# A change to a kernel

A Trainium2 kernel in raw Bass. Each change is traced through the code before it is run; then its result is given, and at the end why.

## The inputs

From the reference program:

~~~python
kernel_name = 'mk_adj_resnorm_d2_adj_r2_2bbd15'
~~~

The reference program's inputs, by name, type and shape:

~~~text
x: float32 [16, 512, 256]
adj: int32 [16, 512, 512]
L0_gnn_attn_w: float32 [3, 512]
L0_gnn_attn_b: float32 [3]
L0_gnn_W1: float32 [3, 256, 1024]
L0_gnn_b1: float32 [3, 1024]
L0_gnn_W2: float32 [3, 1024, 256]
L0_gnn_b2: float32 [3, 256]
L0_gnn_g1: float32 [3, 256]
L0_gnn_beta1: float32 [3, 256]
L0_gnn_g2: float32 [3, 256]
L0_gnn_beta2: float32 [3, 256]
L1_gnn_W_proj: float32 [256, 256]
L1_gnn_W_att: float32 [8, 64]
L1_gnn_b_att: float32 [8]
~~~

## The kernel

This version passes the check below. Parts that the changes do not touch are left out, as marked.

~~~python
from collections import defaultdict
from contextlib import ExitStack
import concourse.bass as bass
from concourse import mybir
F32 = mybir.dt.float32
BF16 = mybir.dt.bfloat16
I32 = mybir.dt.int32
ALU = mybir.AluOpType
ACT = mybir.ActivationFunctionType
AX = mybir.AxisListType
P = 128
GRAPHS, N, D = 16, 512, 256
LAYERS, FF, HEADS, HD = 3, 1024, 8, 32
T = N // P
DT = D // P
FT = FF // P
PAIRS = GRAPHS // 2
SLOTS = 2 * LAYERS
EPS = 1e-5
SLOPE = 0.2
BIG = float(2 ** 100)
LEAST = -3.0e38
BANKS = 2
PARTS = 2
# ... lines 25 to 34 stand in the diff
CONSTS = 13
class Counts:
    def __init__(self):
        self.n = defaultdict(int)
    def skip(self, name, k=1):
        self.n[name] += k
# ... lines 41 to 43 left out
    def due(self, name, k=1):
        self.n[name] += k
        return self.n[name] > 0
    def now(self, name):
        return self.n[name]
def unit_of(u):
    return u // SLOTS, u % SLOTS % 2, u % SLOTS // 2
def made(g):
    p, k = g // SLOTS - 1, g % SLOTS
    table = MADE_AT_LAST if p == PAIRS - 2 else MADE_IN_SLOT
    first = 2 * HEADS * p + sum(table[:k])
    return list(range(first, first + table[k])) if p >= 0 else []
def turned(g):
    return made(g - 1) if g else []
# ... lines 58 to 63 stand in the diff
def first_ends(g):
    p, k = g // SLOTS, g % SLOTS
    return 2 * p if k == SLOTS - 1 else 2 * p - 1 if k == 0 and p else None
def build(nc, x, adj, attn_w, attn_b, w1, b1, w2, b2, g1, beta1, g2, beta2, w_proj, w_att, b_att, out,
          scr_n, scr_t):
    ctx = ExitStack()
    with ctx:
        def sb(name, shape, dt=F32):
            return ctx.enter_context(nc.sbuf_tensor(name, shape, dt))
        def pb(name, shape, dt=F32):
            return ctx.enter_context(nc.psum_tensor(name, shape, dt))
# ... lines 75 to 81 left out
        g1_row = sb("g1_row", [P, LAYERS, D])
        g2_row = sb("g2_row", [P, LAYERS, D])
        be2_row = sb("be2_row", [P, LAYERS, D])
# ... lines 85 to 92 stand in the diff
        xs = [sb(f"xs{s}", [P, T, D + 1]) for s in range(2)]
        mask0 = [sb(f"mask0_{s}", [P, T, N], BF16) for s in range(2)]
        mask1 = [sb(f"mask1_{s}", [P, T, N], BF16) for s in range(2)]
# ... lines 96 to 99 left out
        y_att = sb("y_att", [P, T, D])
# ... lines 101 to 104 left out
        prob0 = sb("prob0", [P, T, N])
        prob1 = [sb(f"prob1_{i}", [P, T, N]) for i in range(RING)]
        junk = prob0[:].rearrange("p t (a d) -> p t a d", a=2)
        raw0 = sb("raw0", [P, 2, T])
        col0 = sb("col0", [P, T])
# ... lines 110 to 115 stand in the diff
        up0, low0 = sb("up0", [P, T]), sb("low0", [P, T])
        up1, low1 = sb("up1", [P, RING, T]), sb("low1", [P, RING, T])
# ... lines 118 to 124 left out
        b2_in = prob1[1][:].rearrange("p t n -> p (t n)")[:, 0:LAYERS * D]
        watt_in = prob1[2][:].rearrange("p t n -> p (t n)")[:, 0:2 * D]
        prod = prob1[2][:, 2, 0:D]
# ... lines 128 to 136 stand in the diff
        av1_h = av1[:].rearrange("p (t i k) -> p t i k", t=T, i=SIDE)
        ff1 = [ffn[0], av0[0], av0[1], ffn[1]]
        def xT(graph):
# ... lines 140 to 147 stand in the diff
        s_colT, s_cols = sem("colT"), sem("cols")
        s_xin = [sem("xin0"), sem("xin1")]
# ... lines 150 to 155 stand in the diff
        s_ve, s_rstd, s_shift = sem("ve"), sem("rstd"), [sem("shift0"), sem("shift1")]
        s_hn, s_hT, s_hTe, s_ff1, s_gelu = sem("hn"), sem("hT"), sem("hTe"), sem("ff1"), sem("gelu")
        s_ff2, s_ff2e, s_hmul, s_x = sem("ff2"), sem("ff2e"), sem("hmul"), sem("x")
        s_x1T, s_x1Te, s_proj, s_xpe = sem("x1T"), sem("x1Te"), sem("proj"), sem("xpe")
        s_x1, s_ends, s_out = sem("x1"), sem("ends"), sem("out")
# ... lines 161 to 166 stand in the diff
            return xin[s] if l == 0 else xs[s]
        def rows(table, l):
            return table[:, l, :].unsqueeze(1).broadcast_to([P, T, D])
        def ring(q):
            return prob1[q % RING]
# ... lines 172 to 174 left out
        def _(sp):
            def load_x(graph):
                sp.dma_start(xin[graph % 2][:, :, 0:D], nodes(x, graph)).then_inc(s_xin[graph % 2], 16)
            def load_adj(graph):
                sp.dma_start(adj_sb[:], nodes(adj, graph)).then_inc(s_adj, 16)
            def load_x0(graph):
                sp.dma_start(x0r[:], nodes(x, graph)).then_inc(s_x0, 16)
            def bcast(dst, src):
                sp.dma_start(dst, src.partition_broadcast(P)).then_inc(s_const, 16)
            def column(dst, src):
                sp.dma_start(dst, src).then_inc(s_const, 16)
            def rows_in(src, at, n):
                column(col_rows[at:at + n, :], src.rearrange("l (t p) -> (l t) p", p=P))
            def store_out(graph):
                sp.wait_ge(s_out, graph + 1)
                sp.dma_start(nodes(out, graph), o1[:]).then_inc(s_outst, 16)
# ... lines 191 to 205 left out
            for l in range(LAYERS):
                sp.dma_start(w1_sb[:, l], w1[l].rearrange("(t p) f -> p t f", p=P)).then_inc(s_wts, 16)
                sp.dma_start(w2_sb[:, l], w2[l].rearrange("(t p) f -> p t f", p=P)).then_inc(s_wts, 16)
            load_x(1)
# ... lines 210 to 245 stand in the diff
                pool.wait_ge(s_ve, c("ve"))
                nc.gpsimd.tensor_tensor(rstd[which][:], veps[which][:], mhalf[:], ALU.pow).then_inc(s_rstd, 1)
                if which not in (ATTENDED, RESIDUAL):
                    c.skip("rstd")
                else:
                    pool.wait_ge(s_rstd, c("rstd"))
                    nc.gpsimd.tensor_tensor(shift[which][:], nmean[which][:], rstd[which][:], ALU.mult).then_inc(s_shift[which], 1)
            inverse_deviation(ATTENDED)
# ... lines 254 to 269 stand in the diff
            c = Counts()
            act.wait_ge(s_colT, 1)
            nc.scalar.copy(cols[:], ffn[0][:, 0:COLS]).then_inc(s_cols, 1)
            act.wait_ge(s_cols, 1)
            c.skip("arg", -LINES)
            def straight(q, t):
                if t == 0:
                    act.wait_ge(s_nm, c("nm"))
# ... lines 278 to 284 stand in the diff
                nc.scalar.activation(dst[:, t, :], pT[t % BANKS][:], ACT.Exp).then_inc(s_prob, 1)
            def transposed(dt, l):
                act.wait_ge(s_hT, c("hT"))
                nc.scalar.activation(hT[:, dt, :], av0[dt][:], ACT.Identity, bias=be1_col[:, l, dt:dt + 1],
                                     scale=g1_col[:, l, dt:dt + 1]).then_inc(s_hTe, 1)
            def gelu(l, f):
                act.wait_ge(s_ff1, c("ff1"))
                nc.scalar.activation(G[:, f, :], ff1[f % len(ff1)][:], ACT.Gelu,
                                     bias=b1_col[:, l, f:f + 1]).then_inc(s_gelu, 1)
            def head_rows(q):
                act.wait_ge(s_av1, c("av1"))
                nc.scalar.copy(rows_of(q), av1[0:AT + HD + 1, :]).then_inc(s_oT, 1)
            def normalise(which, src, dst, done):
                act.wait_ge(s_shift[which], c(f"shift{which}"))
                for t in range(T):
                    last = nc.scalar.activation(dst[:, t, 0:D], src[:, t, :], ACT.Identity, bias=shift[which][:, t:t + 1],
                                                scale=rstd[which][:, t:t + 1])
                last.then_inc(done, 1)
            def first_network_out(graph):
                if graph > 1:
                    act.wait_ge(s_ends, graph - 1)
                normalise(RESIDUAL, x0r, l1x[graph % 2], s_x1)
            def state_out(graph, dt):
                act.wait_ge(s_x1T, c("x1T"))
                nc.scalar.copy(xT(graph)[:, dt, :], av1[:]).then_inc(s_x1Te, 1)
            def values_out(graph, t):
                s = graph % 2
# ... lines 312 to 317 stand in the diff
                probabilities(None, t)
            normalise(ATTENDED, y_att, xs[0], s_hn)
            for dt in range(DT):
                transposed(dt, 0)
            for g in range(UNITS):
                p, s, l = unit_of(g)
                _, s2, l2 = unit_of(g + 1)
                new, heads = made(g), turned(g)
                one, two, end = sides(heads)
                att = g + 1 < UNITS
                begin, ends = begun(g), first_ends(g)
                for f in range(FT):
                    if begin is not None:
                        if f < DT:
# ... lines 332 to 337 stand in the diff
                    straight(None, 1)
                if heads:
                    probabilities(heads[0], 0)
                    probabilities(heads[0], 1)
# ... lines 342 to 352 left out
                if ends is not None and ends % 2 == 0:
                    first_network_out(ends)
                if not att:
                    for dt in range(DT):
# ... lines 357 to 362 stand in the diff
                if one is not None and not att:
                    head_rows(one)
                for q in heads[1:2]:
                    for t in range(T):
# ... lines 367 to 375 left out
                for q in heads[2:3]:
                    probabilities(q, 1)
                if att:
                    for dt in range(DT):
                        transposed(dt, l2)
                for q in new[1:2]:
                    for t in range(T):
                        straight(q, t)
                for q in heads[2:3]:
                    probabilities(q, 2)
                    probabilities(q, 3)
# ... lines 387 to 421 stand in the diff
                for t in range(T):
                    last = v.bn_aggr(mv[:, t, :], stats[:, t, :])
                last.then_inc(s_dch, 1)
                dve.wait_ge(s_dch, c("dch"))
# ... lines 426 to 433 left out
            def make_masks(s):
# ... lines 435 to 437 left out
                v.tensor_scalar(mask0[s][:], adj_sb[:], 0.0, -BIG, ALU.is_le, ALU.mult).then_inc(s_dch, 1)
                dve.wait_ge(s_dch, c("dch"))
# ... lines 440 to 442 left out
                dve.wait_ge(s_dch, c("dch"))
# ... lines 444 to 447 left out
                last.then_inc(s_masks, 1)
                dve.wait_ge(s_masks, c("masks"))
                v.tensor_scalar(own[s][:], own[s][:], 0.0, -BIG, ALU.is_le, ALU.mult).then_inc(s_dch, 1)
                dve.wait_ge(s_dch, c("dch"))
            def keep_masks(s):
                v.tensor_copy(mask1[s][:], mask0[s][:]).then_inc(s_dch, 1)
                dve.wait_ge(s_dch, c("dch"))
# ... lines 455 to 458 left out
                dve.wait_ge(s_dch, c("dch"))
            def scores(s, l):
                if l == 0:
                    dve.wait_ge(s_xin[s], c(f"xin{s}", 16))
                for a in range(2):
                    for t in range(T):
                        last = v.tensor_tensor_reduce(out=junk[:, t, a, :], in0=state(s, l)[:, t, 0:D], in1=aw_row[:, l, a, :],
                                                      scale=1.0, scalar=0.0, op0=ALU.mult, op1=ALU.add,
                                                      accum_out=raw0[:, a, t:t + 1])
                last.then_inc(s_st, 1)
# ... lines 469 to 479 stand in the diff
                dve.wait_ge(s_dch, c("dch"))
                v.tensor_tensor(up, s, nm[:], ALU.add)
                v.scalar_tensor_tensor(low, s, SLOPE, nm[:], ALU.mult, ALU.add).then_inc(s_nm, 1)
                dve.wait_ge(s_nm, c("nm"))
            def first_targets(s):
# ... lines 485 to 504 stand in the diff
                    head_targets(q, t)
                head_maxima(q)
# ... lines 507 to 513 stand in the diff
                v.reciprocal(rec0[:, t:t + 1], bank[:, D:D + 1]).then_inc(s_dch, 1)
                dve.wait_ge(s_dch, c("dch"))
                v.scalar_tensor_tensor(y_att[:, t, :], bank[:, 0:D], rec0[:, t:t + 1], state(s, l)[:, t, 0:D], ALU.mult,
                                       ALU.add).then_inc(s_av0e, 1)
# ... lines 518 to 543 left out
            def fed_forward(s, part):
# ... lines 545 to 549 left out
                v.tensor_tensor(y, ffn[part][:].rearrange("p (t d) -> p t d", d=D), y, ALU.add).then_inc(s_ff2e, 1)
            def layer_ends(s, l):
                dve.wait_ge(s_ff2e, c("ff2e", PARTS))
                statistics(FED, xs[s])
                for t in range(T):
                    last = v.scalar_tensor_tensor(xs[s][:, t, 0:D], xs[s][:, t, 0:D], mv[:, t, 0:1], g2_row[:, l, :],
                                                  ALU.subtract, ALU.mult)
                last.then_inc(s_dch, 1)
                dve.wait_ge(s_dch, c("dch"))
                dve.wait_ge(s_rstd, c("rstd"))
                for t in range(T):
                    last = v.scalar_tensor_tensor(xs[s][:, t, 0:D], xs[s][:, t, 0:D], rstd[FED][:, t:t + 1],
                                                  be2_row[:, l, :], ALU.mult, ALU.add)
                last.then_inc(s_x, 1)
                dve.wait_ge(s_x, c("x"))
            def first_network_ends(graph):
                dve.wait_ge(s_x0, 16 * (graph + 1))
                v.tensor_tensor(x0r[:], xs[graph % 2][:, :, 0:D], x0r[:], ALU.add).then_inc(s_dch, 1)
                dve.wait_ge(s_dch, c("dch"))
                statistics(RESIDUAL, x0r)
                c.skip("rstd")
# ... lines 571 to 576 stand in the diff
            def heads_out(q):
                h, graph = q % HEADS, q // HEADS
                dve.wait_ge(s_back, c("back"))
                v.reciprocal(rec[:], av1_h[:, :, :, HD]).then_inc(s_dch, 1)
                dve.wait_ge(s_dch, c("dch"))
                if h == 0 and graph:
                    dve.wait_ge(s_outst, 16 * graph)
                v.tensor_tensor(o1[:, :, h * HD:(h + SIDE) * HD].rearrange("p t (i k) -> p t i k", i=SIDE),
                                av1_h[:, :, :, 0:HD], rec[:].unsqueeze(3).broadcast_to([P, T, SIDE, HD]),
                                ALU.mult).then_inc(s_av1e, 1)
            def ends_with(q):
                return (q + SIDE) % HEADS == 0
            def graph_sum(graph):
                dve.wait_ge(s_av1e, (graph + 1) * HEADS // SIDE)
                v.scalar_tensor_tensor(o1[:], o1[:], 0.0, l1x[graph % 2][:], ALU.max, ALU.add).then_inc(s_ends, 1)
                dve.wait_ge(s_ends, graph + 1)
                statistics(LAST, o1)
            def graph_out():
                dve.wait_ge(s_rstd, c("rstd"))
                for t in range(T):
                    last = v.tensor_scalar(o1[:, t, :], o1[:, t, :], mv[:, t, 0:1], rstd[LAST][:, t:t + 1],
                                           ALU.subtract, ALU.mult)
                last.then_inc(s_out, 1)
            for b in xin + xs:
                v.memset(b[:, :, D:D + 1], 1.0)
# ... lines 602 to 608 stand in the diff
            products = prod.rearrange("p (h k) -> p h k", h=HEADS)
            for dt in range(DT):
                for a in range(2):
                    v.tensor_tensor(products, wp_sb[:, dt, 0:D].rearrange("p (h k) -> p h k", h=HEADS),
                                    watt[:, :, a, :], ALU.mult).then_inc(s_dch, 1)
                    dve.wait_ge(s_dch, c("dch"))
                    v.tensor_reduce(wp_sb[:, dt, D + a * HEADS:D + (a + 1) * HEADS], products, AX.X, ALU.add).then_inc(s_dch, 1)
                    dve.wait_ge(s_dch, c("dch"))
# ... lines 617 to 628 stand in the diff
            for t in range(T):
# ... lines 630 to 632 left out
            held = []
            for g in range(UNITS):
                (p, s, l), (_, s2, l2) = unit_of(g), unit_of(g + 1)
                k = g % SLOTS
                att = g + 1 < UNITS
                new = made(g)
                one, two, end = sides(turned(g))
                begin, ends = begun(g), first_ends(g)
# ... lines 641 to 645 left out
                if att:
# ... lines 647 to 665 stand in the diff
                    attention(s2, l2, *new[1:2])
                for i, q in enumerate(new[:-1]):
# ... lines 668 to 681 left out
                if k >= SLOTS - 2:
                    keep_masks(k - SLOTS + 2)
                    if p < PAIRS - 1:
# ... lines 685 to 722 stand in the diff
        @block.tensor
        def _(pe):
# ... lines 725 to 728 left out
            te = nc.tensor
            c.skip("prob", -BANKS)
            prob_at, arg_at = {}, {}
            at = T
            for g in range(UNITS):
# ... lines 734 to 740 stand in the diff
            spent, opened, turning = [0], [0], [0]
            def spread(row, col):
                for t in range(T):
                    last = te.transpose(row[:, t * P:(t + 1) * P], col[:, t:t + 1].broadcast_to([P, P]), ident[:])
                return last
            def first_target_row():
# ... lines 747 to 758 stand in the diff
                    pe.wait_ge(s_prob, c.now("prob"))
# ... lines 760 to 763 left out
            def attend(s, l, u, t):
# ... lines 765 to 767 left out
                if c.due("av0e"):
                    pe.wait_ge(s_av0e, c.now("av0e"))
# ... lines 770 to 772 left out
                last.then_inc(s_av0, 1)
# ... lines 774 to 780 stand in the diff
                    for i in range(SIDE):
                        last = te.matmul(av1[i * AT:i * AT + HD + 1, :], xp[q // HEADS % 2][:, j, q % HEADS + i, :],
# ... lines 783 to 797 left out
            def first_product(l, f):
                if f == 0:
                    pe.wait_ge(s_hTe, c("hTe", DT))
                if f in (0, len(ff1) - 1):
                    if c.due("ff2e"):
                        pe.wait_ge(s_ff2e, c.now("ff2e"))
# ... lines 804 to 809 left out
            def second_product(l, n):
                t, quarter = n // 4, n % 4
                if n in (0, 3):
# ... lines 813 to 819 stand in the diff
                if at + D == T // PARTS * D and quarter == 3:
                    last.then_inc(s_ff2, 1)
            def state_in(graph, dt):
                if dt == 0:
                    pe.wait_ge(s_x1, graph + 1)
                    if spent[0]:
                        pe.wait_ge(s_av1e, spent[0])
                else:
                    pe.wait_ge(s_x1Te, DT * graph + dt)
                turning[0] += 1
                for t in range(T):
                    last = te.transpose(av1[:, t * P:(t + 1) * P], l1x[graph % 2][:, t, dt * P:(dt + 1) * P], ident[:])
                last.then_inc(s_x1T, 1)
            def project(graph, t):
                if t == 0:
                    pe.wait_ge(s_x1Te, DT * graph + DT)
                    if spent[0]:
                        pe.wait_ge(s_av1e, spent[0])
                    opened[0] += 1
                else:
                    pe.wait_ge(s_xpe, T * graph + t)
                for dt in range(DT):
# ... lines 842 to 847 stand in the diff
                between(0)
                turn(unit, 1, prob0)
# ... lines 850 to 861 stand in the diff
            attention(0, 0, 0, lambda i: None)
            for dt in range(DT):
# ... lines 864 to 866 left out
            pe.wait_ge(s_wts, 16 * 2 * LAYERS)
            for g in range(UNITS):
                (_, s, l), (_, s2, l2) = unit_of(g), unit_of(g + 1)
                new, heads = made(g), turned(g)
                one, two, end = sides(heads)
# ... lines 872 to 881 stand in the diff
                        second_product(l, 4 + dt)
                    for t in range(T):
# ... lines 884 to 895 stand in the diff
                for t in range(T):
                    for q in heads[:1]:
                        if t == 2:
                            second_product(l, t)
# ... lines 900 to 907 stand in the diff
                    last_graph_begins()
                if one is not None:
                    attend_heads(one)
                for t in range(T):
                    for q in heads[1:2]:
                        turn(q, t, ring(q))
                    if att or t >= DT:
# ... lines 915 to 924 stand in the diff
                    second_product(l, 10 + t)
                    if t == 0 and two is not None:
                        attend_heads(two)
                    if t == 1 and att:
                        for dt in range(DT):
# ... lines 930 to 961 stand in the diff
_INS = ["x", "adj", "L0_gnn_attn_w", "L0_gnn_attn_b", "L0_gnn_W1", "L0_gnn_b1", "L0_gnn_W2", "L0_gnn_b2",
# ... lines 963 to 979 left out
~~~

## The check

Each version is built for the chip and then run in the instruction-level simulator with its race detector on. The run must end, and the outputs must be finite and agree with the reference within bounds. A version can fail by a data race, a semaphore race, a deadlock, NaN or inf, wrong values, a read of memory that it has not written, or a refusal by the build. The simulator fills memory that was never written with NaN and refuses most reads of bytes that still belong to an earlier tile.

## Change 1, to the kernel above

~~~diff
--- before.py
+++ after.py
@@ -25,10 +25,11 @@
 SIDE = 2
 AT = P // SIDE
 RING = 6
-LINES = 4
+LINES = 3
+ROWS = 2
 UNITS = PAIRS * SLOTS
 MADE_IN_SLOT = [3, 3, 3, 3, 2, 2]
-MADE_AT_LAST = [3, 3, 3, 4, 3, 0]
+MADE_AT_LAST = [3, 3, 3, 3, 3, 1]
 LAST_HEADS = (PAIRS - 1) * 2 * HEADS
 ATTENDED, RESIDUAL, FED, LAST = range(4)
 COLS = LAYERS * (2 * DT + FT)
@@ -58,6 +59,9 @@
 def sides(heads):
     ends = [h - 1 if h % SIDE else None for h in heads] + 4 * [None]
     return ends[0], ends[1], ends[2] if ends[2] is not None else ends[3]
+def ended(g):
+    spent = [two for two in sides(turned(g - 1)) if two is not None and (two + SIDE) % HEADS == 0] if g else []
+    return spent[0] // HEADS if spent else None
 def begun(g):
     p, k = g // SLOTS - 1, g % SLOTS
     return None if p < 0 else {0: 2 * p, 2: 2 * p + 1}.get(k)
@@ -85,8 +89,8 @@
         aw_row = sb("aw_row", [P, LAYERS, 2, D])
         ab_row = sb("ab_row", [P, LAYERS])
         ba_row = sb("ba_row", [P, HEADS])
-        bias = sb("bias", [P, LAYERS, D], BF16)
-        ones_b = sb("ones_b", [P, P], BF16)
+        bias = sb("bias", [P, D], BF16)
+        select = sb("select", [P, LAYERS], BF16)
         ident = sb("ident", [P, P])
         mhalf = sb("mhalf", [P, T])
         xin = [sb(f"xin{s}", [P, T, D + 1]) for s in range(2)]
@@ -110,6 +114,7 @@
         raw1 = [sb(f"raw1_{s}", [P, T, 2 * HEADS]) for s in range(2)]
         s1 = [sb(f"s1_{s}", [P, T, HEADS]) for s in range(2)]
         line = sb("line", [P, LINES, N])
+        trow1 = sb("trow1", [P, ROWS, N])
         mx = sb("mx", [P, T])
         zneg = sb("zneg", [P, T])
         nm = sb("nm", [P, T])
@@ -128,9 +133,8 @@
         col_rows = prob1[3][0:COLS, 0, 0:P]
         piece = [prob1[4][:].rearrange("p t n -> p (t n)")[:, i * LAYERS * D // 2:(i + 1) * LAYERS * D // 2].bitcast(BF16)
                  for i in range(3)]
-        bias_flat = bias[:].rearrange("p l d -> p (l d)")
         ffn = [pb(f"ffn{i}", [P, N]) for i in range(BANKS)]
-        trow = pb("trow", [P, N])
+        trow0 = pb("trow", [P, N])
         pT = [pb(f"pT{i}", [P, N]) for i in range(BANKS)]
         av0 = [pb(f"av0_{i}", [P, N]) for i in range(BANKS)]
         av1 = pb("av1", [P, N])
@@ -140,8 +144,14 @@
             h = graph * HEADS
             if graph == GRAPHS - 1:
                 return hT
-            free = h - 1 if graph % 2 else h + 1 if graph == GRAPHS - 2 else h + 3
-            return ring(free)[:, 0:DT, :]
+            return ring(room(graph))[:, 0:DT, :]
+        def targets_of(graph):
+            if graph == GRAPHS - 1:
+                return y_att[0:HEADS, 0:DT, :].rearrange("p t n -> p (t n)")
+            return ring(room(graph))[0:HEADS, DT, :]
+        def room(graph):
+            h = graph * HEADS
+            return h - 1 if graph % 2 else h + 1 if graph == GRAPHS - 2 else h + 3
         def sem(name):
             return ctx.enter_context(nc.semaphore(name))
         s_const, s_wts, s_setup, s_init, s_idn = sem("const"), sem("wts"), sem("setup"), sem("init"), sem("idn")
@@ -150,6 +160,8 @@
         s_x0, s_adj, s_outst = sem("x0"), sem("adj"), sem("outst")
         s_masks = sem("masks")
         s_st, s_trow, s_mt, s_nm = sem("st"), sem("trow"), sem("mt"), sem("nm")
+        s_rowsT, s_rows, s_rowst, s_mt1 = sem("rowsT"), sem("rows"), sem("rowst"), sem("mt1")
+        s_trow1 = [sem(f"trow1_{i}") for i in range(ROWS)]
         s_line, s_arg, s_pt, s_prob = sem("line"), sem("arg"), sem("pt"), sem("prob")
         s_av0, s_av0e = sem("av0"), sem("av0e")
         s_av1, s_oT, s_back, s_av1e = sem("av1"), sem("oT"), sem("back"), sem("av1e")
@@ -161,6 +173,7 @@
         s_dch = sem("dch")
         s_passed = sem("passed")
         block = ctx.enter_context(nc.Block())
+        rows_dram = nc.dram_tensor("rows_dram", (GRAPHS, HEADS, N), F32, kind="Internal").ap()
         def nodes(dram, graph):
             return dram.rearrange("g (t p) d -> g p t d", p=P)[graph]
         def state(s, l):
@@ -210,36 +223,67 @@
             sp.wait_ge(s_masks, 1)
             load_adj(1)
             load_x0(0)
-            for p in range(PAIRS):
+            def store_rows(graph):
+                sp.wait_ge(s_rows, graph + 1)
+                sp.dma_start(rows_dram[graph], targets_of(graph)).then_inc(s_rowst, 16)
+                sp.wait_ge(s_rowst, 16 * (graph + 1))
+            def load_row(q):
+                if q >= ROWS:
+                    sp.wait_ge(s_mt1, q - ROWS + 1)
+                sp.dma_start(trow1[:, q % ROWS, :],
+                             rows_dram[q // HEADS, q % HEADS].partition_broadcast(P)).then_inc(s_trow1[q % ROWS], 16)
+            def load_rows(heads):
+                for q in heads:
+                    if (q + ROWS) // HEADS == q // HEADS:
+                        load_row(q + ROWS)
+            def first_rows(graph):
+                store_rows(graph)
+                for q in range(graph * HEADS, graph * HEADS + ROWS):
+                    load_row(q)
+            for g in range(UNITS):
+                p, k = g // SLOTS, g % SLOTS
                 last = p == PAIRS - 1
-                if not last:
+                new = made(g)
+                if k == 0 and not last:
                     sp.wait_ge(s_masks, 2 * p + 2)
                     load_adj(2 * p + 2)
                     sp.wait_ge(s_av0e, (SLOTS * p + 1) * T)
                     load_x(2 * p + 2)
+                if begun(g) is not None and begun(g) % 2 == 0:
+                    first_rows(begun(g))
+                load_rows(new[:1])
+                if ended(g) is not None:
+                    store_out(ended(g))
+                if begun(g) is not None and begun(g) % 2:
+                    first_rows(begun(g))
+                load_rows(new[1:2])
+                if k == 0 and not last:
                     sp.wait_ge(s_av0e, (SLOTS * p + 2) * T)
                     load_x(2 * p + 3)
-                if p > 1:
-                    store_out(2 * p - 3)
-                if p:
+                if k == SLOTS - 2 and not last:
+                    sp.wait_ge(s_masks, 2 * p + 3)
+                    load_adj(2 * p + 3)
+                load_rows(new[2:])
+                if k == 1 and p:
                     sp.wait_ge(s_x1, 2 * p)
                     load_x0(2 * p)
-                    store_out(2 * p - 2)
-                if not last:
-                    sp.wait_ge(s_masks, 2 * p + 3)
-                    load_adj(2 * p + 3)
-                sp.wait_ge(s_x1, 2 * p + 1)
-                load_x0(2 * p + 1)
-            for graph in range(GRAPHS - 3, GRAPHS):
-                store_out(graph)
+                if k == SLOTS - 1:
+                    sp.wait_ge(s_x1, 2 * p + 1)
+                    load_x0(2 * p + 1)
+            first_rows(GRAPHS - 2)
+            store_out(GRAPHS - 3)
+            load_rows(range(LAST_HEADS, LAST_HEADS + ROWS))
+            first_rows(GRAPHS - 1)
+            load_rows(range(LAST_HEADS + ROWS, GRAPHS * HEADS))
+            store_out(GRAPHS - 2)
+            store_out(GRAPHS - 1)
             sp.wait_ge(s_outst, 16 * GRAPHS)
         @block.gpsimd
         def _(pool):
             c = Counts()
             nc.gpsimd.memset(ident[:], 0.0).then_inc(s_idn, 1)
-            nc.gpsimd.memset(ones_b[:], 1.0).then_inc(s_idn, 1)
             nc.gpsimd.memset(mhalf[:], -0.5).then_inc(s_idn, 1)
-            pool.wait_ge(s_idn, 3)
+            pool.wait_ge(s_idn, 2)
             nc.gpsimd.affine_select(out=ident[:], in_=ident[:], compare_op=ALU.not_equal, fill=1.0, base=0,
                                     pattern=[[-1, P]], channel_multiplier=1).then_inc(s_idn, 1)
             def inverse_deviation(which):
@@ -254,16 +298,17 @@
             for g in range(UNITS):
                 if g:
                     inverse_deviation(FED)
-                if first_ends(g) is not None:
+                if g + 1 == UNITS:
+                    inverse_deviation(RESIDUAL)
+                if ended(g) is not None:
+                    inverse_deviation(LAST)
+                if first_ends(g) is not None and g + 1 < UNITS:
                     inverse_deviation(RESIDUAL)
                 if g + 1 < UNITS:
                     inverse_deviation(ATTENDED)
-                for two in sides(turned(g)):
-                    if two is not None and (two + SIDE) % HEADS == 0:
-                        inverse_deviation(LAST)
             inverse_deviation(FED)
             inverse_deviation(RESIDUAL)
-            for graph in range(GRAPHS - 2, GRAPHS):
+            for graph in range(GRAPHS - 3, GRAPHS):
                 inverse_deviation(LAST)
         @block.scalar
         def _(act):
@@ -278,7 +323,8 @@
                 if c.due("arg"):
                     act.wait_ge(s_arg, c.now("arg"))
                 src, low = (prob0, low0[:, t:t + 1]) if q is None else (ring(q), low1[:, q % RING, t:t + 1])
-                nc.scalar.activation(line[:, t % LINES, :], src[:, t, :], ACT.Identity, bias=low, scale=SLOPE).then_inc(s_line, 1)
+                c.skip("straight")
+                nc.scalar.activation(line[:, c.now("straight") % LINES, :], src[:, t, :], ACT.Identity, bias=low, scale=SLOPE).then_inc(s_line, 1)
             def probabilities(q, t):
                 act.wait_ge(s_pt, c("pt"))
                 dst = prob0 if q is None else ring(q)
@@ -312,6 +358,9 @@
                 act.wait_ge(s_proj, c("proj"))
                 nc.scalar.copy(xp[s][:, t, :, 0:HD], av1[:, 0:D].rearrange("p (h k) -> p h k", h=HEADS))
                 nc.scalar.copy(raw1[s][:, t, :], av1[:, D:D + 2 * HEADS]).then_inc(s_xpe, 1)
+            def targets_out(graph):
+                act.wait_ge(s_rowsT, graph + 1)
+                nc.scalar.copy(targets_of(graph), av1[0:HEADS, :]).then_inc(s_rows, 1)
             for t in range(T):
                 straight(None, t)
             for t in range(T):
@@ -332,6 +381,8 @@
                             state_out(begin, f)
                         elif f < DT + T:
                             values_out(begin, f - DT)
+                        elif f == DT + T:
+                            targets_out(begin)
                     gelu(l, f)
                 if att:
                     straight(None, 0)
@@ -357,6 +408,7 @@
                         state_out(GRAPHS - 2, dt)
                     for t in range(T):
                         values_out(GRAPHS - 2, t)
+                    targets_out(GRAPHS - 2)
                 for q in new[:1]:
                     for t in range(T):
                         straight(q, t)
@@ -387,35 +439,35 @@
                 for q in heads[3:]:
                     for t in range(T):
                         probabilities(q, t)
-                if not att:
-                    for t in range(T):
-                        straight(LAST_HEADS, t)
                 for q in new[2:]:
                     for t in range(T):
                         straight(q, t)
                 if end is not None:
                     head_rows(end)
-                if ends is not None and ends % 2:
-                    first_network_out(ends)
-            for h in range(LAST_HEADS, GRAPHS * HEADS):
+                if g and first_ends(g - 1) is not None and first_ends(g - 1) % 2:
+                    first_network_out(first_ends(g - 1))
+            for h in range(LAST_HEADS - 1, GRAPHS * HEADS):
                 n = h - LAST_HEADS
-                if n == 2:
-                    first_network_out(GRAPHS - 1)
                 for t in range(T):
                     if h + 1 < GRAPHS * HEADS:
                         straight(h + 1, t)
                     probabilities(h, t)
-                    if n == 3 and t % 2:
-                        state_out(GRAPHS - 1, t // 2)
-                    if n == 5:
+                    if n == 2 and t < DT:
+                        state_out(GRAPHS - 1, t)
+                    if n == 3:
                         values_out(GRAPHS - 1, t)
-                    if n and h % SIDE == 0 and t == 1:
+                    if h % SIDE == 0 and t == (1 if n != 2 else 2):
                         head_rows(h - SIDE)
+                if n == 1:
+                    first_network_out(GRAPHS - 1)
+                if n == 3:
+                    targets_out(GRAPHS - 1)
             head_rows(GRAPHS * HEADS - SIDE)
         @block.vector
         def _(dve):
             c = Counts()
             v = nc.vector
+            at = [0]
             def aggregate(which):
                 dve.wait_ge(s_dch, c("dch"))
                 dve.sem_inc(s_passed, 1)
@@ -469,11 +521,10 @@
                 dve.wait_ge(s_st, c("st"))
                 v.tensor_scalar(col0[:], raw0[:, 0, :], ab_row[:, l:l + 1], None, ALU.add).then_inc(s_dch, 1)
                 dve.wait_ge(s_dch, c("dch"))
-            def masked_targets(out_, mask, t):
-                return v.tensor_tensor_reduce(out=out_[:, t, :], in0=trow[:], in1=mask[:, t, :], scale=1.0, scalar=LEAST,
+            def masked_targets(out_, targets, mask, t):
+                return v.tensor_tensor_reduce(out=out_[:, t, :], in0=targets, in1=mask[:, t, :], scale=1.0, scalar=LEAST,
                                               op0=ALU.add, op1=ALU.max, accum_out=mx[:, t:t + 1])
             def maxima(s, up, low):
-                dve.wait_ge(s_mt, c("mt"))
                 v.scalar_tensor_tensor(zneg[:], mx[:], -1.0, s, ALU.mult, ALU.subtract).then_inc(s_dch, 1)
                 dve.wait_ge(s_dch, c("dch"))
                 v.scalar_tensor_tensor(nm[:], zneg[:], SLOPE, zneg[:], ALU.mult, ALU.min).then_inc(s_dch, 1)
@@ -485,20 +536,22 @@
                 dve.wait_ge(s_trow, c("trow"))
                 dve.sem_inc(s_passed, 1)
                 for t in range(T):
-                    last = masked_targets(prob0, mask0[s], t)
+                    last = masked_targets(prob0, trow0[:], mask0[s], t)
                 last.then_inc(s_mt, 1)
+                dve.wait_ge(s_mt, c("mt"))
                 maxima(col0[:], up0[:], low0[:])
             def head_targets(q, t):
                 if t == 0:
-                    dve.wait_ge(s_trow, c("trow"))
+                    dve.wait_ge(s_trow1[q % ROWS], 16 * (q // ROWS + 1))
                     if q >= RING:
                         before = q - RING
                         dve.wait_ge(s_back if before % SIDE else s_av1, before // SIDE + 1)
                     dve.sem_inc(s_passed, 1)
-                last = masked_targets(ring(q), mask1[q // HEADS % 2], t)
+                last = masked_targets(ring(q), trow1[:, q % ROWS, :], mask1[q // HEADS % 2], t)
                 if t == T - 1:
-                    last.then_inc(s_mt, 1)
+                    last.then_inc(s_mt1, 1)
             def head_maxima(q):
+                dve.wait_ge(s_mt1, q + 1)
                 maxima(s1[q // HEADS % 2][:, :, q % HEADS], up1[:, q % RING, :], low1[:, q % RING, :])
             def head_line(q):
                 for t in range(T):
@@ -507,7 +560,8 @@
             def exponents(q, t):
                 dve.wait_ge(s_line, c("line"))
                 m, up = (prob0[:, t, :], up0[:, t:t + 1]) if q is None else (ring(q)[:, t, :], up1[:, q % RING, t:t + 1])
-                v.scalar_tensor_tensor(m, m, up, line[:, t % LINES, :], ALU.add, ALU.max).then_inc(s_arg, 1)
+                at[0] += 1
+                v.scalar_tensor_tensor(m, m, up, line[:, at[0] % LINES, :], ALU.add, ALU.max).then_inc(s_arg, 1)
             def attended(s, l, t):
                 bank = av0[t % BANKS]
                 dve.wait_ge(s_av0, c("av0"))
@@ -571,6 +625,7 @@
             def graph_begins(graph):
                 s = graph % 2
                 dve.wait_ge(s_xpe, T * (graph + 1))
+                dve.wait_ge(s_rowst, 16 * (graph + 1))
                 v.tensor_tensor(s1[s][:], raw1[s][:, :, 0:HEADS], ba_row[:].unsqueeze(1).broadcast_to([P, T, HEADS]),
                                 ALU.add).then_inc(s_dch, 1)
                 dve.wait_ge(s_dch, c("dch"))
@@ -602,7 +657,7 @@
             for b in xp:
                 v.memset(b[:, :, :, HD:HD + 1], 1.0)
             v.memset(bias[:], 0.0).then_inc(s_init, 1)
-            dve.wait_ge(s_idn, 4)
+            dve.wait_ge(s_idn, 3)
             make_masks(0)
             dve.wait_ge(s_const, 16 * CONSTS)
             watt = watt_in.rearrange("p (h a k) -> p h a k", h=HEADS, a=2)
@@ -617,12 +672,18 @@
             v.tensor_tensor(be1_in, be1_in, b2_in, ALU.add).then_inc(s_dch, 1)
             dve.wait_ge(s_dch, c("dch"))
             dve.wait_ge(s_init, 1)
+            for l in range(LAYERS):
+                last = v.tensor_reduce(select[:, l:l + 1], ident[:, 3 * l:3 * l + 3], AX.X, ALU.max)
+            last.then_inc(s_dch, 1)
+            dve.wait_ge(s_dch, c("dch"))
             for i in range(3):
                 v.tensor_copy(piece[i], be1_in).then_inc(s_dch, 1)
                 dve.wait_ge(s_dch, c("dch"))
                 v.tensor_tensor(be1_in, be1_in, piece[i], ALU.subtract)
-                v.scalar_tensor_tensor(bias_flat, piece[i], ident[:, i:i + 1], bias_flat, ALU.mult, ALU.add).then_inc(s_dch, 1)
-                dve.wait_ge(s_dch, c("dch"))
+                for l in range(LAYERS):
+                    v.scalar_tensor_tensor(bias[:], piece[i][:, l * D:(l + 1) * D], ident[:, 3 * l + i:3 * l + i + 1], bias[:],
+                                           ALU.mult, ALU.add).then_inc(s_dch, 1)
+                    dve.wait_ge(s_dch, c("dch"))
             dve.sem_inc(s_setup, 1)
             scores(0, 0)
             first_targets(0)
@@ -647,19 +708,28 @@
                     first_targets(s2)
                 else:
                     first_network_ends(ends)
+                done = ended(g)
+                if done is not None:
+                    graph_sum(done)
                 for q in held:
                     for t in range(T):
                         exponents(q, t)
+                if done is not None:
+                    graph_out()
                 held = new[-1:]
-                if begin is not None:
-                    graph_begins(begin)
-                for t in range(T):
-                    for q in new[:1]:
+                soon = new[:1] if begin is None or begin % 2 else []
+                for t in range(T):
+                    for q in soon:
                         head_targets(q, t)
                     if att:
                         exponents(None, t)
+                for q in soon:
+                    head_maxima(q)
+                if begin is not None:
+                    graph_begins(begin)
                 for q in new[:1]:
-                    head_maxima(q)
+                    if not soon:
+                        head_line(q)
                 if att:
                     if ends is not None:
                         first_network_ends(ends)
@@ -685,38 +755,33 @@
                         make_masks(k - SLOTS + 2)
                 if two is not None:
                     heads_out(two)
-                    if ends_with(two):
-                        graph_sum(two // HEADS)
-                        graph_out()
                 if not att:
                     graph_begins(GRAPHS - 2)
                     head_line(LAST_HEADS)
-                    head_line(LAST_HEADS + 1)
                 fed_forward(s, 1)
                 if end is not None:
                     heads_out(end)
-                    if ends_with(end):
-                        graph_sum(end // HEADS)
-                        graph_out()
-            for h in range(LAST_HEADS, GRAPHS * HEADS):
+            for h in range(LAST_HEADS - 1, GRAPHS * HEADS):
                 n = h - LAST_HEADS
+                done = h % SIDE and ends_with(h - 1 - SIDE)
                 for t in range(T):
                     exponents(h, t)
                     if h + 2 < GRAPHS * HEADS:
                         head_targets(h + 2, t)
-                    if t == 1 and n > SIDE and h % SIDE:
+                    if t == 1 and n > 0 and h % SIDE:
                         heads_out(h - 1 - SIDE)
+                        if done:
+                            graph_sum((h - 1 - SIDE) // HEADS)
                 if h + 2 < GRAPHS * HEADS:
                     head_maxima(h + 2)
+                if n > 0 and done:
+                    graph_out()
+                if n == -1:
+                    layer_ends(1, LAYERS - 1)
                 if n == 0:
-                    layer_ends(1, LAYERS - 1)
-                if n == 1:
                     first_network_ends(GRAPHS - 1)
-                if n == 5:
+                if n == 4:
                     graph_begins(GRAPHS - 1)
-                if n > SIDE and h % SIDE and ends_with(h - 1 - SIDE):
-                    graph_sum(GRAPHS - 2)
-                    graph_out()
             heads_out(GRAPHS * HEADS - SIDE)
             graph_sum(GRAPHS - 1)
             graph_out()
@@ -734,7 +799,7 @@
                 for unit in made(g - 1)[-1:] + [("x", g + 1)] * (g + 1 < UNITS) + made(g)[:-1]:
                     arg_at[unit] = at
                     at += T
-            for q in range(LAST_HEADS, GRAPHS * HEADS):
+            for q in range(LAST_HEADS - 1, GRAPHS * HEADS):
                 arg_at[q] = at
                 at += T
             arg_at["x", 0] = 0
@@ -747,12 +812,7 @@
                 pe.wait_ge(s_st, c("st"))
                 if c.due("mt"):
                     pe.wait_ge(s_mt, c.now("mt"))
-                spread(trow, raw0[:, 1, :]).then_inc(s_trow, 1)
-            def target_row(q):
-                pe.wait_ge(s_xpe, T * (q // HEADS + 1))
-                if c.due("mt"):
-                    pe.wait_ge(s_mt, c.now("mt"))
-                spread(trow, raw1[q // HEADS % 2][:, :, HEADS + q % HEADS]).then_inc(s_trow, 1)
+                spread(trow0, raw0[:, 1, :]).then_inc(s_trow, 1)
             def turn(q, t, src):
                 pe.wait_ge(s_arg, arg_at[q] + t + 1)
                 if c.due("prob"):
@@ -774,7 +834,7 @@
             def attend_heads(q):
                 pe.wait_ge(s_prob, prob_at[q + 1, T - 1])
                 pe.wait_ge(s_x1Te, turning[0])
-                pe.wait_ge(s_xpe, T * opened[0])
+                pe.wait_ge(s_rows, opened[0])
                 if spent[0]:
                     pe.wait_ge(s_av1e, spent[0])
                 for j in range(T):
@@ -813,7 +873,7 @@
                     pe.wait_ge(s_gelu, c("gelu", 2))
                 part, at = t // (T // PARTS), t % (T // PARTS) * D
                 if quarter == 0:
-                    te.matmul(ffn[part][:, at:at + D], ones_b[:], bias[:, l, :], start=True, stop=False)
+                    te.matmul(ffn[part][:, at:at + D], select[:, l:l + 1].broadcast_to([P, P]), bias[:], start=True, stop=False)
                 for f in range(quarter * FT // 4, (quarter + 1) * FT // 4):
                     last = te.matmul(ffn[part][:, at:at + D], G[:, f, t * P:(t + 1) * P], w2_sb[:, l, f, :],
                                      start=False, stop=f == FT - 1)
@@ -842,6 +902,11 @@
                     last = te.matmul(av1[:, 0:D + 2 * HEADS], xT(graph)[:, dt, t * P:(t + 1) * P], wp_sb[:, dt, :],
                                      start=dt == 0, stop=dt == DT - 1)
                 last.then_inc(s_proj, 1)
+            def targets_in(graph):
+                pe.wait_ge(s_xpe, T * (graph + 1))
+                for t in range(T):
+                    last = te.transpose(av1[0:HEADS, t * P:(t + 1) * P], raw1[graph % 2][:, t, HEADS:2 * HEADS], ident[:])
+                last.then_inc(s_rowsT, 1)
             def attention(s, l, u, between):
                 unit = ("x", u)
                 turn(unit, 0, prob0)
@@ -850,12 +915,11 @@
                 attend(s, l, u, 0)
                 turn(unit, 2, prob0)
                 attend(s, l, u, 1)
-                between(1)
                 turn(unit, 3, prob0)
                 attend(s, l, u, 2)
-                between(2)
+                between(1)
                 attend(s, l, u, 3)
-            pe.wait_ge(s_idn, 4)
+            pe.wait_ge(s_idn, 3)
             pe.wait_ge(s_const, 16 * CONSTS)
             te.transpose(ffn[0][:, 0:COLS], col_rows, ident[0:COLS, 0:COLS]).then_inc(s_colT, 1)
             first_target_row()
@@ -872,10 +936,7 @@
                 att = g + 1 < UNITS
                 begin = begun(g)
                 def between(i):
-                    if i != 1:
-                        second_product(l, 4 + i // 2)
-                    elif len(new) > 1:
-                        target_row(new[1])
+                    second_product(l, 4 + i)
                 def last_graph_begins():
                     for dt in range(DT):
                         state_in(GRAPHS - 2, dt)
@@ -884,12 +945,15 @@
                         project(GRAPHS - 2, t)
                         if t < DT:
                             second_product(l, 6 + t)
+                    targets_in(GRAPHS - 2)
                 for f in range(FT):
                     if begin is not None:
                         if f < DT:
                             state_in(begin, f)
                         elif f < DT + T:
                             project(begin, f - DT)
+                        elif f == DT + T:
+                            targets_in(begin)
                     if f == FT - 3 and att:
                         first_target_row()
                     first_product(l, f)
@@ -900,8 +964,6 @@
                         turn(q, t, ring(q))
                     if t != 2 or not heads:
                         second_product(l, t)
-                    if t == 0 and new:
-                        target_row(new[0])
                 if att:
                     attention(s2, l2, g + 1, between)
                 else:
@@ -915,10 +977,6 @@
                         second_product(l, 6 + t)
                 if one is not None:
                     heads_back(one)
-                if len(new) > 2:
-                    target_row(new[2])
-                if not att:
-                    target_row(LAST_HEADS)
                 for t in range(T):
                     for q in heads[2:3]:
                         turn(q, t, ring(q))
@@ -930,32 +988,28 @@
                             transpose_state(s2, dt)
                     if t == 1 and two is not None:
                         heads_back(two)
-                if len(new) > 3:
-                    target_row(new[3])
                 for q in heads[3:]:
                     for t in range(T):
                         turn(q, t, ring(q))
-                if not att:
-                    target_row(LAST_HEADS + 1)
                 second_product(l, 14)
                 if end is not None:
                     attend_heads(end)
                 second_product(l, 15)
                 if end is not None:
                     heads_back(end)
-            for h in range(LAST_HEADS, GRAPHS * HEADS):
+            for h in range(LAST_HEADS - 1, GRAPHS * HEADS):
                 n = h - LAST_HEADS
-                if h + 2 < GRAPHS * HEADS:
-                    target_row(h + 2)
                 for t in range(T):
                     turn(h, t, ring(h))
-                    if n == 3 and t % 2:
-                        state_in(GRAPHS - 1, t // 2)
-                    if n == 5:
+                    if n == 2 and t < DT:
+                        state_in(GRAPHS - 1, t)
+                    if n == 3:
                         project(GRAPHS - 1, t)
-                    if n and h % SIDE == 0 and t == 1:
+                    if h % SIDE == 0 and t == (1 if n != 2 else 2):
                         attend_heads(h - SIDE)
-                if n and h % SIDE == 0:
+                if n == 3:
+                    targets_in(GRAPHS - 1)
+                if h % SIDE == 0:
                     heads_back(h - SIDE)
             attend_heads(GRAPHS * HEADS - SIDE)
             heads_back(GRAPHS * HEADS - SIDE)
~~~

### Trace

1. The diff, in its order:
- Constants: `LINES` 4→3, `ROWS = 2`, `MADE_AT_LAST` ends in 3, 1. New `ended(g)`.
- Buffers: `bias` becomes [128,256] bf16, `ones_b` becomes `select`, `trow1` is [128,2,512] fp32, and PSUM `trow` is renamed `trow0`.
- `room` and `targets_of` give staging rows. New semaphores: `s_rowsT`, `s_rows`, `s_rowst`, `s_mt1`, `s_trow1[2]`. New `rows_dram`.
- The sync queue has new store, row and load order. The pool reorders deviations and drops one memset, so idn is 3.
- ACT: `line` is indexed by a running count, `targets_out` is added, the tail starts at `LAST_HEADS - 1`.
- DVE: `line` is indexed by `at[0]`, head targets are read from `trow1`, graph sums move, bias is built by layer.
- PE: `target_row` is removed, `targets_in` is added, the bias matmul uses `select`, `between` is reduced to two calls.

2. Does the running index match on both engines? ACT does `c.skip("straight")` and writes `line[:, c.now("straight") % LINES]`, so slots 1, 2, 0, 1. DVE does `at[0] += 1` and reads `line[:, at[0] % LINES]`: 1, 2, 0, 1. PE's `arg_at` gives the exponent order: held head of the previous unit, then x, then `made(g)[:-1]`. ACT ends a unit with `new[2:]`, then starts the next with x, so the sequences agree. Contents are paired correctly.

3. Overwrite protection: `c.skip("arg", -LINES)` starts the count at -3. Calls 1, 2 and 3 give -2, -1, 0 with no wait. Call 4 gives 1 and waits `s_arg >= 1`. In general call n waits for exponent n-3. No slot is overwritten early. The price is that in a group of four, t = 3 now waits for exponent t = 0 of the same head; with 4 slots it waited only for the previous group.

4. Initial group: ACT issues x straights 0 to 3. Call 4 waits for the first exponent; DVE needs only `s_line >= 1` for it, so this one proceeds.

5. Heads made: g=6 gives p=0, k=0, heads [0,1,2]; g=7 gives [3,4,5]; g=8 gives [6,7,8]; g=11 gives [14,15]. At g=6 ACT's last straights are `for q in new[2:]`, head 2. Is exponent (2,0) available before ACT must move on? DVE sets `held = new[-1:]` in g=6 and handles only `new[:-1]` there. The exponents of head 2 come in g=7, after `first_targets(s2)`. `arg_at` confirms this order: `made(g - 1)[-1:]` comes first in unit g.

6. What does `first_targets(s2)` in g=7 need? It waits `s_trow`, posted by PE's `first_target_row()`, issued at `f == FT - 3`, f=5, after `first_product(l, 4)`. `ff1` has four entries, so f=4 rewrites `ffn[0]`, which `gelu(l, 0)` reads. The gelu wait of `first_product` is among the lines left out, but the reuse of the bank requires it. `gelu(l, 0)` of g=7 is on ACT's queue after g=6's straights; the Trainium skill gives ScalarE a strict FIFO, and the waits on its queue are taken in order.

7. The cycle: ACT `straight(2, 3)` waits for exponent (2,0). DVE is at `first_targets` before it, waiting for `s_trow`. PE is at first product 4, waiting for gelu 0. ACT's gelu 0 lies behind `straight(2, 3)`. Does another instruction raise `s_arg`? Printed code increments it only in `exponents`, and `arg_at` counts exactly those. Nothing breaks the circle.

8. Does the same appear without relying on the left-out gelu wait? At g=8 the turned heads are [3,4,5], `sides` gives one=2, end=4. ACT does `straight(8, 3)` and then `head_rows(4)`, which posts `s_oT`. DVE does `heads_out(4)`, waiting `s_back`, before g=9's held exponents (8,0). PE's `heads_back(4)` turns the rows that `head_rows` wrote, so it needs `s_oT`. The same circle closes there by another path. It would also occur at g=47, where head 111's fourth straight needs the tail's exponent, while `heads_out(two)` precedes that tail.

9. Row staging: `targets_in` writes av1[0:8], ACT copies it to `targets_of(graph)` with `s_rows`, the sync queue waits `s_rows` and stores. It then waits the full `16 * (graph + 1)` on `s_rowst` before loading. The Trainium skill makes that full completion count the ordering between two DMAs. Store before load is closed.

10. Two row slots each have their own semaphore. Head q waits `16 * (q // 2 + 1)`, and `load_row(q)` waits `s_mt1 >= q - 1`, posted after the reads of head q-2. A later load on the same slot cannot be in flight, so no shared-count confusion arises. PE's `attend_heads` waits `s_rows >= opened[0]`, so av1 has been copied before reuse.

11. Bias: `select[:, l]` is the maximum over ident columns 3l to 3l+2, so ones on partitions 3l to 3l+2. `bias` row 3l+i holds piece i of layer l. The matmul sums exactly the three pieces. idn counts ident and mhalf memsets plus the select: 3, which the three changed waits match. These values close.

12. SBUF growth: `line` -2048, `trow1` +4096, `bias` -1024, `ones_b` about -250: near 0.75 KiB. The total cannot be formed because buffer lines are left out.

13. Weighing: the row path and bias path close on printed waits. The slot reduction makes ACT wait inside the held head for an exponent that DVE reaches only after work behind ACT's own queue. It does not depend on timing. The first encounter is expected at the change from unit 6 to unit 7, before any output leaves. The forecast is a hang.

Verdict before the run: it deadlocks (chance of passing: 7 in 100).

### Result

The version deadlocked.

~~~text
DeadlockException: Deadlock detected!
simulate(): machine quiescent with 35 timeline(s) still parked — deadlock:
  core 0 I-105: parked on SemWait { wait: SyncWait { sync_type: semaphore, id: 120, ant_name: Some("mt1"), wait_mode: sem_ge_imm, wait_value: Some(4), wait_reg: None }, receive_overhead_ns: 0 }
  core 0 I-1261: parked on SemWait { wait: SyncWait { sync_type: semaphore, id: 124, ant_name: Some("arg"), wait_mode: sem_ge_imm, wait_value: Some(41), wait_reg: None }, receive_overhead_ns: 8 }
  core 0 I-15568: parked on SemWait { wait: SyncWait { sync_type: semaphore, id: 141, ant_name: Some("gelu"), wait_mode: sem_ge_imm, wait_value: Some(57), wait_reg: None }, receive_overhead_ns: 29 }
[cut]
~~~

## Trying a fix

Step 7 found it: `arg` 41 is `straight(2, 3)` on exponent (2,0), `gelu` 57 is unit 7's `gelu(l, 0)`, and `mt1` 4 is `load_row(5)`. Four `LINES` cut the circle; `ROWS = 1` pays their 2 KiB. The printed sync tail orders stores and loads circularly too.

~~~diff
--- before.py
+++ after.py
@@ -26,6 +26,6 @@
 AT = P // SIDE
 RING = 6
-LINES = 3
-ROWS = 2
+LINES = 4
+ROWS = 1
 UNITS = PAIRS * SLOTS
 MADE_IN_SLOT = [3, 3, 3, 3, 2, 2]
@@ -271,10 +271,10 @@
                     sp.wait_ge(s_x1, 2 * p + 1)
                     load_x0(2 * p + 1)
-            first_rows(GRAPHS - 2)
-            store_out(GRAPHS - 3)
-            load_rows(range(LAST_HEADS, LAST_HEADS + ROWS))
-            first_rows(GRAPHS - 1)
-            load_rows(range(LAST_HEADS + ROWS, GRAPHS * HEADS))
-            store_out(GRAPHS - 2)
+            for graph in range(GRAPHS - 2, GRAPHS):
+                h = graph * HEADS
+                first_rows(graph)
+                load_rows(range(h, h + 3))
+                store_out(graph - 1)
+                load_rows(range(h + 3, h + HEADS))
             store_out(GRAPHS - 1)
             sp.wait_ge(s_outst, 16 * GRAPHS)
~~~

`straight(2, 3)` then waits for the previous group's last exponent, and SBUF keeps its size. One row slot stays ordered by `s_mt1`. In the tail, head 114's row no longer waits for `store_out(13)`, which follows head 113's work; rows 116 to 119 precede 120, and `store_out(14)` precedes row 124. The risk is left-out vector order around head targets, or another fault hidden until now; a pass is somewhat likelier than not. Chance of passing: 66 in 100.

The patched version passed the check.

The pass confirms that four `line` slots with one row slot fit and run to the end with right values; the patched version was not run on a chip. It cures the hang, but takes back the smaller `LINES` and the second row slot: row q + 1 can no longer load before `head_targets` of head q has finished. The sync hunk was not tested alone, so its need rests on the printed waits.

## Why change 1 failed

The deciding rule is the one that step 6 names: each queue's waits are taken in order. With four slots and groups of four, each straight waited for the exponent of the same t in the previous group, so no group waited for itself.

The second fault is in the sync queue's tail, and was not run separately. `store_out(GRAPHS - 3)` waits for `graph_out` at head 113, while DVE at head 112 already needs row 114, loaded after that store. `first_rows(GRAPHS - 1)` waits for `targets_out` after head 115, while head 114 needs row 116, loaded later still. `store_out(GRAPHS - 2)` stands behind the load of row 127, which waits for `head_targets(125, 3)`. DVE reaches that only after `heads_out(120)`, which waits for the store. A queue that both stores and loads must issue each transfer before any wait that depends on it.

A chip would hang as well, since these are real semaphore waits on in-order queues.

The trace in hindsight. The forecast was right. Steps 5 to 7 decided it, and the message confirms them. Step 7 placed PE at first product 4 on a left-out gelu wait; the message confirms the semaphore and the value, though not that product.

Step 13 claims too much: "The row path and bias path close on printed waits". The bias path closes, but the row path has its own cycles in the sync tail.

Step 11 is loose on one count: of the three changed `s_idn` waits only DVE's and PE's are 3. The pool's is 2, for the two memsets before the select, and that is right too.

Step 8's circles at heads 8 and 111 rest partly on left-out lines and were not run; the patched version removes them by giving `line` its fourth slot back.

To carry over. When a ring shared by two in-order queues loses a slot, recount which write first waits within its own group, and check whether the awaited reader sits behind later work of the writer's queue. When stores and loads share a queue, check the tail order in the same way.
